# A change to a kernel

A Trainium2 kernel in raw Bass. Each change is traced through the code before it is run; then its result is given, and at the end why.

## The inputs

From the reference program:

~~~python
kernel_name = 'mk_adj_preln_d2_adj_r2_fd6dc4'
~~~

The reference program's inputs, by name, type and shape:

~~~text
x: float32 [8, 1024, 256]
adj: int32 [8, 1024, 1024]
L0_gnn_attn_w: float32 [3, 512]
L0_gnn_attn_b: float32 [3]
L0_gnn_W1: float32 [3, 256, 1024]
L0_gnn_b1: float32 [3, 1024]
L0_gnn_W2: float32 [3, 1024, 256]
L0_gnn_b2: float32 [3, 256]
L0_gnn_g1: float32 [3, 256]
L0_gnn_beta1: float32 [3, 256]
L0_gnn_g2: float32 [3, 256]
L0_gnn_beta2: float32 [3, 256]
L1_gnn_W: float32 [256, 256]
L1_gnn_a: float32 [512, 1]
~~~

## The kernel

This version passes the check below. Parts that the changes do not touch are left out, as marked.

~~~python
import math
from contextlib import ExitStack
import concourse.bass as bass
from concourse import mybir
P = 128
BATCH, N, D = 8, 1024, 256
LAYERS, FF = 3, 1024
NT = N // P
KD = D // P
FT = FF // P
HALF = N // 2
HT = NT // 2
# ... lines 13 to 16 left out
NF = 2 * FT
LAG = 2
GRING = 3
ORDER = [(0, 0), (1, 0), (0, 1), (1, 1), (0, 2), (2, 0), (0, 3), (1, 2), (2, 1), (3, 0), (1, 3), (2, 2),
         (3, 1), (4, 0), (2, 3), (3, 2), (4, 1), (5, 0), (3, 3), (4, 2), (5, 1), (6, 0), (4, 3), (5, 2),
         (7, 0), (6, 1), (7, 1), (6, 2), (7, 2), (5, 3), (6, 3), (7, 3)]
STEPS = len(ORDER)
STEP_OF = {gl: k for k, gl in enumerate(ORDER)}
RAW_AT = {0: 1, 3: 2, 7: 3, 11: 4, 15: 5, 19: 6, 23: 7}
GAT_AT = {5: 0, 8: 1, 12: 2, 16: 3, 20: 4, 24: 5, 28: 6, 29: 7}
LATE = {2, 3, 4, 26, 27, 28}
VERY_LATE = {1, 6, 24}
AHEAD = {11, 15, 19, 23}
END = 24
FREE_FB = {0, 7, 30, 31}
TAIL = {30, 31}
def is_gat(k):
    return ORDER[k][1] == LAYERS
# ... lines 35 to 38 left out
def variant(q):
    return "tail" if q in TAIL else "late" if q in LATE else "very late" if q in VERY_LATE else "ahead" if q in AHEAD else "early"
HALF_CARRY = {0, 7, 30, 31}
RB_CARRY = {0, 30, 31}
CARRY = {0} | {k for k in range(1, STEPS) if is_gat(k - 1) or k in VERY_LATE}
GAT_FFN_LATE = {5}
SUM_AT = {k if k in GAT_FFN_LATE else k + 1: g for k, g in GAT_AT.items() if g < 7}
MAX_FE = {2: (0,), 3: (1,), 4: (2,), 5: (3,), 6: (4,), 7: (5,), 8: (6,), 9: (7,)}
MAX_FC = {2: (0,), 3: (1,), 4: (2,), 5: (3,), 6: (4,), 7: (5, 6), 8: (7,)}
MAX_GX = {2: (0, 1), 3: (2, 3), 4: (4, 5), 5: (6, 7)}
# ... lines 49 to 55 stand in the diff
ALL16 = tuple(range(2 * NT))
TO12 = tuple(range(12))
# ... lines 58 to 61 left out
UNITS_FV = {19: (0, 1), 20: (2, 3), 21: (4, 5), 22: (6, 7), 23: (8, 9), END: (10, 11)}
UNITS_FG = {23: (0, 1), END: (2, 3, 4, 5, 6, 7)}
UNITS_FC = {11: (0, 1), 12: (2, 3), 13: (4, 5), 14: (6, 7), 15: (8, 9), 16: (10, 11), 17: (12, 13, 14, 15)}
# ... lines 65 to 73 stand in the diff
UNITS_G6 = {7: (0, 1), END: (2, 3, 4, 5, 6, 7)}
MAX_GL = {4: (0, 1), 5: (2, 3), 6: (4, 5), 7: (6, 7)}
UNITS_GL = {END: TO12}
# ... lines 77 to 88 stand in the diff
    q = k + 1
    if q >= STEPS:
        return dict(col=None, ct=None, s1=None, sj=None, row={}, units={}, shift={})
    v = variant(q)
    if q == 30:
        return dict(col=None, ct=0, s1=1, sj=1, row=MAX_TA, units=UNITS_TA, shift=SHIFT_TA)
    if q == 31:
        return dict(col=1, ct=2, s1=4, sj=3, row=MAX_TB, units=UNITS_TB, shift=SHIFT_TB)
    if q == 8:
        return dict(col=None, ct=1, s1=3, sj=5, r2=4, row=MAX_F8, units=UNITS_FE, shift=SHIFT_F8)
    if q == 7:
        return dict(col=None, ct=0, s1=1, sj=1, row=MAX_G6, units=UNITS_G6, shift=SHIFT_G6)
    if v == "ahead":
        return dict(col=None, ct=None, s1=None, sj=None, row={}, units=UNITS_GA, shift=SHIFT_GA)
    if v == "early":
        if is_gat(k - 1) and k - 1 in GAT_AT:
            return dict(col=None, ct=1, s1=2, sj=3, row=MAX_GL, units=UNITS_GL, shift=SHIFT_GL)
        if is_gat(k) and k in GAT_AT:
            return dict(col=None, ct=0, s1=1, sj=2, row=MAX_GX, units=UNITS_GE, shift=SHIFT_GE)
        if is_gat(k):
            return dict(col=None, ct=0, s1=2, sj=3, row=MAX_GE, units=UNITS_GE, shift=SHIFT_GE)
        if k in CARRY:
            return dict(col=None, ct=0, s1=1, sj=3, row=MAX_FD, units=UNITS_FE, shift=SHIFT_FE)
        if q + 1 in AHEAD:
            return dict(col=None, ct=0, s1=1, sj=2, row=MAX_FC, units=UNITS_FC, shift=SHIFT_FC)
        return dict(col=None, ct=0, s1=1, sj=2, row=MAX_FE, units=UNITS_FE, shift=SHIFT_FE)
# ... lines 115 to 127 stand in the diff
        return {0: (8, 9, 10, 11), 1: (12, 13), 2: (14, 15)}
    return {0: (12, 13), 1: (14, 15)}
def three_banks(q):
# ... lines 131 to 142 stand in the diff
    x_v = x.rearrange("b (t p) d -> b p t d", p=P)
    out_v = out.rearrange("b (t p) d -> b p t d", p=P)
    adj_v = adj.rearrange("b (t p) n -> b p t n", p=P)
    bb_scratch = nc.dram_tensor("bb_scratch", (LAYERS, D), f32).ap()
    w_scratch = nc.dram_tensor("w_scratch", (LAYERS, P, 4 * 2048), f16).ap()
    ctx = ExitStack()
    with ctx:
        def sb(name, shape, dt=f32):
            return ctx.enter_context(nc.sbuf_tensor(name, shape, dt))
        def ps(name, shape, dt=f32):
            return ctx.enter_context(nc.psum_tensor(name, shape, dt))
        def sem(name):
            return ctx.enter_context(nc.semaphore(name))
# ... lines 156 to 158 left out
        xx = sb("xx", [P, 3, NT, D + 2])
# ... lines 160 to 162 left out
        gT = sb("gT", [P, GRING, 2, HALF], f16)
# ... lines 164 to 169 left out
        aw = sb("aw", [P, LAYERS + 1, 2, D])
        ab = sb("ab", [P, LAYERS])
        nab = sb("nab", [P, LAYERS])
# ... lines 173 to 178 stand in the diff
        identb = sb("identb", [P, P], bf16)
        notib = sb("notib", [P, P], bf16)
        sel = sb("sel", [64, NT, P], bf16)
        sel8 = sb("sel8", [64, NT], bf16)
        cT = sb("cT", [64, P], bf16)
# ... lines 184 to 186 left out
        s1 = sb("s1", [P, NT])
# ... lines 188 to 210 left out
        v2, vn, va = (hTf[:, i * 4 * D:(i + 1) * 4 * D].bitcast(f32).rearrange("p (r d) -> p r d", r=2)
# ... lines 212 to 225 left out
        def row_bank(q):
            return FBB if q in FREE_FB else RB
# ... lines 228 to 235 left out
        FB = [FBB[:, i * HALF:(i + 1) * HALF] for i in range(2)]
        RB = ps("RB", [P, N])
        TH = ps("TH", [P, KD, 2 * P])
        TP = ps("TP", [P, KD, 2 * P])
# ... lines 240 to 245 stand in the diff
        aw0_ready = sem("aw0_ready")
# ... lines 247 to 271 left out
        ct_done = sem("ct_done")
# ... lines 273 to 289 left out
        wv_done = sem("wv_done")
        elu_exp = sem("elu_exp")
        elu_max = sem("elu_max")
# ... lines 293 to 309 left out
        cT_done = sem("cT_done")
        cc_done = sem("cc_done")
        x_done = sem("x_done")
# ... lines 313 to 316 left out
        ptl_done = sem("ptl_done")
# ... lines 318 to 323 stand in the diff
        mul_done = [sem(f"mul_done{i}") for i in range(2)]
# ... lines 325 to 329 left out
        LN1, LN2, LNR, LNG = range(4)
        def layer(k):
            return ORDER[k][1]
        def weight_loads(k):
            ls = [layer(i) for i in range(k + 1) if not is_gat(i)]
# ... lines 335 to 349 left out
        GAT_STEP = {g: STEP_OF[(g, 3)] for g in range(BATCH)}
        block = ctx.enter_context(nc.Block())
        @block.sync
        def _(sp):
# ... lines 354 to 365 left out
            def load_gb(gb, g, beta, l, s):
                sp.dma_start(gb[:, 0, :], g[l].partition_broadcast(P)).then_inc(s, 16)
                sp.dma_start(gb[:, 1, :], beta[l].partition_broadcast(P)).then_inc(s, 16)
# ... lines 369 to 424 left out
            def step(k):
# ... lines 426 to 432 left out
                if k in GAT_AT:
# ... lines 434 to 440 left out
                    else:
                        sp.wait_ge(nms_done, 8 * (GAT_STEP[5] + 1))
# ... lines 443 to 451 left out
                if k in RAW_AT:
                    r = RAW_AT[k]
                    if r >= 3:
                        sp.wait_ge(agg_done, 8 * GAT_STEP[r - 3] + 8)
# ... lines 456 to 490 left out
        def _(pool):
# ... lines 492 to 496 left out
            pool.memset(xx[:, :, :, D:D + 2], 1.0).then_inc(const_ready, 1)
# ... lines 498 to 513 left out
            def ln_rstd(kind, i, j):
                n = 4 * i + j + 1
                c = slice(2 * j, 2 * j + 2)
                pool.wait_ge(st_done[kind], 8 * i + 2 * j + 2)
                pool.tensor_scalar(ve[:, kind, c], mv[:, kind, c, 1], 1.0, EPS,
                                   op0=ALU.mult, op1=ALU.add).then_inc(eps_done[kind], 1)
                pool.tensor_scalar(ng[:, kind, c], mv[:, kind, c, 0], -1.0, 0.0,
                                   op0=ALU.mult, op1=ALU.add).then_inc(eps_done[kind], 1)
                pool.wait_ge(eps_done[kind], 2 * n)
                pool.tensor_tensor(out=rs[:, kind, c], in0=ve[:, kind, c], in1=mhalf[:, :], op=ALU.pow)\
                    .then_inc(pow_done[kind], 1)
                pool.wait_ge(pow_done[kind], n)
                pool.tensor_tensor(out=nb[:, kind, c], in0=ng[:, kind, c], in1=rs[:, kind, c],
                                   op=ALU.mult).then_inc(nb_done[kind], 1)
            def affine(kind, k, t):
                gb, s = ((gb1, gb1_ready), (gb2, gb2_ready))[kind]
                v = xc[:, k % 2, t, :]
                o = (v, xx[:, slot(k), t, 0:D])[kind]
# ... lines 532 to 537 stand in the diff
                    pool.wait_ge(norm_done[kind], n)
                pool.tensor_tensor(out=v, in0=v, in1=gb[:, 0, :], op=ALU.mult).then_inc(mul_done[kind], 1)
                pool.wait_ge(mul_done[kind], n)
                pool.tensor_tensor(out=o, in0=v, in1=gb[:, 1, :], op=ALU.add).then_inc(aff_done[kind], 1)
            def self_edges(g, t):
                pool.wait_ge(nm_done, 8 * g + t + 1)
                d = nm[:, g % 3, t, t * P:(t + 1) * P]
                pool.tensor_tensor(out=d, in0=d, in1=notib[:, :], op=ALU.mult).then_inc(dfix_done, 1)
            def x1_add(g, t):
                if t == 0:
                    pool.wait_ge(x1_ready, 16 * (g + 1))
                pool.wait_ge(aff_done[1], 8 * fi(STEP_OF[(g, 2)]) + t + 1)
# ... lines 550 to 557 stand in the diff
                ln_rstd(LN2, fi(k), 3)
                for t in range(HT, NT):
                    affine(LN2, k, t)
            def ffn_step(k):
                i = fi(k)
                raw, gat = RAW_AT.get(k), GAT_AT.get(k)
                def x1_pair(j):
                    if gat is not None:
# ... lines 566 to 569 left out
                low_first = not (k + 1 in VERY_LATE and raw is not None)
# ... lines 571 to 587 left out
                for n in range(NF):
# ... lines 589 to 596 left out
                    if n == 1:
# ... lines 598 to 601 left out
                        if k in GAT_FFN_LATE:
                            ln_rstd(LNG, gat, 2)
                            ln_rstd(LNG, gat, 3)
                    if raw is not None and early:
# ... lines 606 to 608 left out
                    if gat is not None and early and n in (1, 3, 5, 7):
                        ln_rstd(LNG, gat, n // 2)
                    if n == 12:
                        ln_rstd(LN2, i, 1)
# ... lines 613 to 619 stand in the diff
                if gat == 6:
                    node_sum(gat)
            def gat_step(k):
                g = ORDER[k][0]
                gat = GAT_AT.get(k)
                if gat is not None:
                    i = fi(k - 1)
                    ln_rstd(LN2, i, 2)
                    ln_rstd(LN2, i, 3)
                    for t in range(HT):
                        x1_add(gat, t)
                    affine(LN2, k - 1, 4)
                    affine(LN2, k - 1, 5)
                    final(g, 0)
                    affine(LN2, k - 1, 6)
# ... lines 635 to 654 left out
            def node_sum(g):
                acc = csum[:, g % 2, :]
                v = xx[:, g % 3, :, 0:D]
                for t in range(1, NT):
                    if t == 1 or t % 2 == 0:
                        pool.wait_ge(wv_done, 4 * g + t // 2 + 1)
                    if t > 1:
                        pool.wait_ge(part_done, 7 * g + t - 1)
                    pool.tensor_tensor(out=acc, in0=v[:, 0, :] if t == 1 else acc, in1=v[:, t, :],
                                       op=ALU.add).then_inc(part_done, 1)
            def biases():
# ... lines 666 to 668 left out
                pool.tensor_tensor(out=b2f, in0=b2f, in1=bef, op=ALU.add).then_inc(bb_done, 1)
            def gat_weight():
                gwf = hTf[:, 0:1024].bitcast(f32)
                gwh, gwl = (gw[:, i, :, :].rearrange("p k d -> p (k d)") for i in range(2))
                pool.tensor_scalar(gwf, gwf, W_SCALE, 0.0, op0=ALU.mult, op1=ALU.add).then_inc(gw_step, 1)
# ... lines 674 to 690 left out
        def _(act):
            def normalise(kind, k, t):
                i = fi(k) if kind in (LN1, LN2) else k
                act.wait_ge(nb_done[kind], 4 * i + t // 2 + 1)
# ... lines 695 to 702 left out
                act.activation(dst, src, ACT.Relu if kind in (LNR, LNG) else ACT.Identity,
                               bias=nb[:, kind, t:t + 1], scale=rs[:, kind, t:t + 1])\
                   .then_inc(norm_done[kind], 1)
# ... lines 706 to 708 left out
            def ht_high(k, j):
# ... lines 710 to 712 left out
                if j == 0 and k > 0 and is_gat(k - 1):
                    act.wait_ge(o_ready, 8 * (ORDER[k - 1][0] + 1))
                act.activation(hT[:, 0, :, 2 * P * j:2 * P * (j + 1)], TH[:, :, :], ACT.Copy)\
                   .then_inc(hth_done, 1)
            def gelu(k, n):
                i = NF * fi(k) + n
                f = n % FT
                act.wait_ge(f1_done, i + 1)
                if n == 0:
                    act.wait_ge(b1c_done, layer(k) + 1)
                src = FB[i % 2][:, :]
                act.activation(src, src, ACT.Gelu, bias=b1c[:, layer(k), f:f + 1], scale=1.0 / W_SCALE)\
                   .then_inc(gelu_done, 1)
                act.wait_ge(gelu_done, i + 1)
                if i >= GRING:
                    act.wait_ge(*second_done(i - GRING))
                act.activation(gT[:, i % GRING, 0, :], src, ACT.Copy).then_inc(ghi_done, 1)
            def exps(q, u):
                h, jt = divmod(u, NT)
                act.wait_ge(x_done, 16 * q + u + 1)
                v = pw[:, jt, h * HALF:(h + 1) * HALF]
                act.activation(v, v, ACT.Exp, bias=sj2[:, q % 2, jt:jt + 1]).then_inc(exp_done, 1)
            def r2_copy(q):
                act.wait_ge(row1_done, q + 1)
                if q > 0:
                    act.wait_ge(x_done, 16 * q)
                l = layer(q)
                if l < LAYERS:
                    act.activation(r2s[:, :], RB[:, :], ACT.Identity, bias=nab[:, l:l + 1],
                                   scale=-(1.0 - SLOPE)).then_inc(r2_done, 1)
                else:
                    act.activation(r2s[:, :], RB[:, :], ACT.Copy, scale=-(1.0 - SLOPE)).then_inc(r2_done, 1)
# ... lines 745 to 748 left out
            def gat_pair(g, j):
                act.wait_ge(pt_done, 4 * g + j + 1)
# ... lines 751 to 757 stand in the diff
                act.activation(vn[:, t % 2, :], vn[:, t % 2, :], ACT.Exp).then_inc(elu_exp, 1)
                act.activation(va[:, t % 2, :], v2[:, t % 2, :], ACT.Relu, scale=rden[:, t:t + 1])\
                   .then_inc(elu_max, 1)
            def piece_high(i):
# ... lines 762 to 765 left out
                if i % 2 == 0:
                    for kd in range(KD):
                        c = slice(kd * FF, (kd + 1) * FF)
                        ins = act.activation(hi[:, c], raw[:, c], ACT.Identity, bias=zero1[:, 0:1],
# ... lines 770 to 788 left out
            def closing(k):
                if k + 1 < STEPS:
# ... lines 791 to 803 left out
                    shifts(k, END)
                    done = [u for at, us in tabs["units"].items() if is_gat(k) and at < NT for u in us]
                    for u in range(len(done), NT):
                        exps(k + 1, u)
            def ffn_step(k):
# ... lines 809 to 812 left out
                for t in range(NT):
                    if k in HALF_CARRY:
                        for u in carried(k).get(t, ()):
                            exps(k, u)
                    if raw is not None and k + 1 in VERY_LATE and t % 2 == 1:
# ... lines 818 to 823 stand in the diff
                        r2_copy(k + 1)
                    shifts(k, t)
# ... lines 826 to 845 stand in the diff
                        piece_high(2 * k + n // 12)
                    if tabs["s1"] == 8 + n:
                        r2_copy(k + 1)
                    shifts(k, 8 + n)
                    if raw is not None and early and n in (5, 7, 8, 9):
                        normalise_pair(LNR, raw, (5, 7, 8, 9).index(n))
                    if k + 2 in AHEAD and n == 12:
                        r2_copy(k + 2)
                    if gat is not None and early:
# ... lines 855 to 858 left out
                        if n in (4, 6, 8, 10):
                            gat_pair(gat, n // 2 - 2)
# ... lines 861 to 942 left out
        def _(dve):
            col_count = [0]
            def statistics(kind, i, tiles, src):
                for t in tiles:
                    if 8 * i + t >= 2:
                        dve.wait_ge(st_done[kind], 8 * i + t - 1)
                    dve.bn_stats(st[:, kind, t % 2, :], src[:, t, 0:D]).then_inc(bs_done[kind], 1)
                for t in tiles:
                    dve.wait_ge(bs_done[kind], 8 * i + t + 1)
                    dve.bn_aggr(mv[:, kind, t, :], st[:, kind, t % 2, :]).then_inc(st_done[kind], 1)
# ... lines 953 to 965 left out
            def residual2(k, t):
# ... lines 967 to 971 left out
                ins = dve.scalar_tensor_tensor(out=v, in0=o, scalar=1.0 / W_SCALE, in1=v, op0=ALU.mult,
# ... lines 973 to 978 left out
            def scores(q, t):
                g, l = ORDER[q]
                src = xx[:, g % 3, t, 0:D]
                if l == 0:
                    dve.wait_ge(norm_done[LNR], 8 * g + t + 1)
                elif l == LAYERS:
                    dve.wait_ge(wv_done, 4 * g + t // 2 + 1)
                else:
                    dve.wait_ge(aff_done[1], 8 * fi(STEP_OF[(g, l - 1)]) + t + 1)
                n = scores_made[0]
                scores_made[0] += 1
                if n > 0:
                    dve.wait_ge(si_done, n)
                dve.tensor_tensor_reduce(out=junk[:, 0, :], in0=src, in1=aw[:, l, 0, :], scale=1.0,
                                         scalar=0.0, op0=ALU.mult, op1=ALU.add,
                                         accum_out=sc[:, q % 4, 1, t:t + 1]).then_inc(si_done, 1)
                if n > 0:
                    dve.wait_ge(sc_done, n)
                dve.tensor_tensor_reduce(out=junk[:, 1, :], in0=src, in1=aw[:, l, 1, :], scale=1.0,
                                         scalar=0.0, op0=ALU.mult, op1=ALU.add,
                                         accum_out=sc[:, q % 4, 0, t:t + 1]).then_inc(sc_done, 1)
            scores_made = [0]
            def col(ins):
# ... lines 1002 to 1016 left out
            def cT_copy(q):
                dve.wait_ge(ct_done, q + 1)
                dve.tensor_copy(cT[:, :], TPb[0:64, 0:P]).then_inc(cT_done, 1)
            def constants(q):
# ... lines 1021 to 1027 left out
                dve.wait_ge(col_step, col(ins))
# ... lines 1029 to 1054 left out
            def score(q, u):
# ... lines 1056 to 1059 left out
                dve.scalar_tensor_tensor(out=pw[:, jt, half], in0=r2s[:, half],
                                         scalar=sj8[:, q % 2, jt:jt + 1],
                                         in1=b,
                                         op0=ALU.max, op1=ALU.add).then_inc(x_done, 1)
# ... lines 1064 to 1068 left out
            def g_low(k, n):
                i = NF * fi(k) + n
                dve.wait_ge(ghi_done, i + 1)
                dve.tensor_tensor(out=gT[:, i % GRING, 1, :], in0=FB[i % 2][:, :], in1=gT[:, i % GRING, 0, :],
                                  op=ALU.subtract).then_inc(glo_odd if n % 2 else glo_even, 1)
# ... lines 1074 to 1089 left out
            def gat_edges(g):
# ... lines 1091 to 1094 left out
                for t in range(NT):
                    d = nm[:, g % 3, t, t * P:(t + 1) * P]
                    dve.scalar_tensor_tensor(out=d, in0=ident[:, :], scalar=dgm[:, t:t + 1], in1=d,
                                             op0=ALU.mult, op1=ALU.add).then_inc(dg_step, 1)
# ... lines 1099 to 1106 left out
            def elu_a(k, t):
# ... lines 1108 to 1116 left out
                dve.scalar_tensor_tensor(out=den[:, t:t + 1], in0=e, scalar=float(N), in1=o[:, D:D + 1],
                                         op0=ALU.mult, op1=ALU.add).then_inc(den_done, 1)
                dve.scalar_tensor_tensor(out=v2[:, t % 2, :], in0=csum[:, g % 2, :], scalar=e,
                                         in1=o[:, 0:D], op0=ALU.mult, op1=ALU.add)\
                   .then_inc(ob_free, 1)
                dve.wait_ge(den_done, n)
                dve.reciprocal(rden[:, t:t + 1], den[:, t:t + 1]).then_inc(rden_done, 1)
                dve.wait_ge(rden_done, 8 * k + t + 1)
# ... lines 1125 to 1137 stand in the diff
                               nm2[:, 6144:8192].bitcast(f16))
                if i % 2 == 0:
                    for kd in range(KD):
                        c = slice(kd * FF, (kd + 1) * FF)
                        ins = dve.scalar_tensor_tensor(out=lo[:, c], in0=raw[:, c], scalar=g1s[:, 1 + i // 2, kd:kd + 1],
                                                       in1=hi[:, c], op0=ALU.mult, op1=ALU.subtract)
                else:
                    ins = dve.scalar_tensor_tensor(out=lo, in0=raw, scalar=W_SCALE, in1=hi, op0=ALU.mult,
# ... lines 1146 to 1165 left out
            def prepare(k, at):
                tabs = prep_tables(k)
                tile_scores(k, at)
                if tabs["col"] == at:
                    columns(k + 1)
                if tabs["ct"] == at:
                    cT_copy(k + 1)
                    constants(k + 1)
                mask_rows(k + 1, tabs["row"].get(at, ()))
# ... lines 1175 to 1192 left out
            def ffn_step(k):
# ... lines 1194 to 1196 left out
                for t in range(NT):
                    if t in (4, 6):
                        ht_low(k, t // 2 - 2)
                    if t == 7:
                        prepare(k, 7)
                        g_low(k, 0)
                    residual1(k, t)
                    if t < 7:
                        prepare(k, t)
                    for u in carried(k).get(t, ()):
                        score(k, u)
                    if raw is not None and not early:
                        if t % 2 == 0:
                            raw_statistics(raw, t // 2)
                        edges(raw, t)
                    if k == 0 and t in (3, 5, 6):
# ... lines 1213 to 1221 stand in the diff
                        if n == 0:
                            gat_statistics(gat, 2)
                            gat_statistics(gat, 3)
                        if n in (1, 5):
                            ht_low(k, 2 + n // 5)
                        if n in (1, 2, 3, 5):
# ... lines 1228 to 1235 stand in the diff
                        ht_low(k, 2 + n // 4)
                    if k < 2 and n == 7:
# ... lines 1238 to 1240 left out
                    if n == 8:
# ... lines 1242 to 1247 stand in the diff
                            columns(k + 2)
# ... lines 1249 to 1252 left out
                    if n == 14 and k in SUM_AT and k not in GAT_FFN_LATE:
                        gat_sum(SUM_AT[k])
# ... lines 1255 to 1258 left out
                    if raw is not None:
                        if not early:
                            if n < 4:
                                scores(RAW_STEP[raw], 2 * n)
# ... lines 1263 to 1265 left out
                        else:
# ... lines 1267 to 1271 left out
                            if n >= 8:
                                scores(RAW_STEP[raw], n - 8)
                    if gat is not None and early:
# ... lines 1275 to 1280 left out
                        if n == 13 and gat == 6:
# ... lines 1282 to 1289 stand in the diff
                if k in GAT_FFN_LATE:
                    unit_scores(k, END)
                for t in range(HT, NT):
                    residual2(k, t)
                if k not in GAT_FFN_LATE:
                    unit_scores(k, END)
                statistics2(k, 2)
                statistics2(k, 3)
                if k in GAT_FFN_LATE:
# ... lines 1299 to 1301 left out
                if k + 2 in AHEAD:
                    mask_rows(k + 2, MAX_AHEAD[END])
                elif nxt is not None and k + 3 not in AHEAD:
                    if k in GAT_FFN_LATE:
                        scores(nxt, 0)
                        scores(nxt, 1)
                    scores(nxt, 2)
                    scores(nxt, 3)
            def gat_step(k):
                gat = GAT_AT.get(k)
                for t in range(NT):
# ... lines 1313 to 1323 stand in the diff
                    if k == 30 and t < 2:
                        scores(31, 4 + 2 * t)
                        scores(31, 5 + 2 * t)
                    prepare(k, t)
                    if not early_units:
                        for u in carried(k).get(t, ()):
                            score(k, u)
                    for u in prep_tables(k)["units"].get(t, ()):
                        score(k + 1, u)
                    if k == 29 and t == 3:
# ... lines 1334 to 1340 stand in the diff
                    for t in range(HT):
                        scores(GAT_STEP[gat], t)
                    return
                if k == 6:
                    finish(k)
                    tile_scores(k, END)
# ... lines 1347 to 1350 left out
            def w0_low(m):
# ... lines 1352 to 1354 left out
                if m < KD:
                    dve.scalar_tensor_tensor(out=wb[:, 1, c], in0=raw[:, c], scalar=g1s[:, 0, m:m + 1],
                                             in1=wb[:, 0, c], op0=ALU.mult, op1=ALU.subtract).then_inc(w0_lo, 1)
# ... lines 1358 to 1366 left out
            dve.memset(zero1[:, :], 0.0).then_inc(zero_done, 1)
# ... lines 1368 to 1373 left out
            for j in range(NT // 2):
                scores(0, 2 * j)
                scores(0, 2 * j + 1)
                if j == 1:
                    dve.wait_ge(wct_done, 1)
                    dve.tensor_copy(wc[:, :], THf[:, 0:LAYERS * (FT + 2 * KD)]).then_inc(wc_done, 1)
                    dve.wait_ge(wc_done, 1)
                    dve.tensor_scalar(g1s[:, :, :], g1c, W_SCALE, None, ALU.mult).then_inc(g1s_done, 1)
# ... lines 1382 to 1390 left out
            dve.wait_ge(aw_ready, 16 * LAYERS)
# ... lines 1392 to 1397 left out
        def _(pe):
            th_after, tp_after = [], []
# ... lines 1400 to 1430 left out
            def transpose_h(k, j):
                pe.wait_ge(norm_done[LN1], 8 * fi(k) + 2 * j + 2)
                if th_after:
                    pe.wait_ge(*th_after[-1])
# ... lines 1435 to 1485 left out
            def transpose_c(q):
# ... lines 1487 to 1491 left out
                tp_after.append((cT_done, q + 1))
            def spread(v, done, bank):
                for t in range(NT):
                    ins = mm(bank[:, t * P:(t + 1) * P], sel[32 * v:32 * v + 32, t, :],
                             cT[32 * v:32 * v + 32, :], True, True)
# ... lines 1497 to 1510 stand in the diff
                else:
                    pe.wait_ge(r2_done, q + 1)
                spread(0, rowj_done, row_bank(q))
            def unit(q, u):
                h, jt = divmod(u, NT)
                b = score_bank(q, u)
                if u == 0 and q in FREE_FB:
                    pe.wait_ge(r2_done, q + 1)
                elif u == 0:
# ... lines 1520 to 1522 left out
                if b == "TH" and th_after:
# ... lines 1524 to 1535 stand in the diff
                ins.then_inc(mt_done, 1)
                if b == "TH":
                    th_after.append((x_done, 16 * q + u + 1))
                elif b == "TP":
                    tp_after.append((x_done, 16 * q + u + 1))
            def gat_transpose(g, j):
# ... lines 1542 to 1546 left out
                                           ident[:, :])
                ins.then_inc(pt_done, 1)
# ... lines 1549 to 1557 stand in the diff
                        mm(o, v[:, 0, kd, rows], gw[:, 0, kd, :], kd == 0, False)
# ... lines 1559 to 1565 stand in the diff
                else:
                    pe.wait_ge(wv_done, 4 * g + 4)
# ... lines 1568 to 1570 left out
                else:
                    for jt in range(NT):
                        ins = mm(TPf[:, 0:D], onesf[:, :], xx[:, g % 3, jt, 0:D], jt == 0, jt == NT - 1)
                ins.then_inc(cs_done, 1)
                tp_after.append((csc_done, g + 1))
            def prepare(k, at):
                tabs = prep_tables(k)
                if tabs["ct"] == at:
                    transpose_c(k + 1)
                if tabs["s1"] == at:
                    spread_s1(k + 1)
                if tabs["sj"] == at:
                    spread_sj(k + 1)
                for u in tabs["units"].get(at, ()):
                    unit(k + 1, u)
            def ffn_step(k):
                gat = GAT_AT.get(k)
                early = gat is not None and k not in GAT_FFN_LATE
                for t in range(NT):
# ... lines 1590 to 1596 left out
                    prepare(k, t)
# ... lines 1598 to 1601 left out
                for n in range(NF):
                    prepare(k, 8 + n)
                    if k + 2 in AHEAD:
# ... lines 1605 to 1607 left out
                            spread_s1(k + 2)
# ... lines 1609 to 1616 stand in the diff
                        transpose_h(k, 3)
                    if k < 2 and n == 6:
                        bias_product(1 + k)
                    if early and n in (6, 8, 10, 12):
                        gat_product(gat, (n - 6) // 2)
                    if early and n in (3, 5, 7, 9):
                        gat_transpose(gat, (n - 3) // 2)
                    if k in SUM_AT and n == (14 if k in GAT_FFN_LATE else 13):
                        gat_colsum(SUM_AT[k])
                    if n + LAG < NF:
                        hidden(k, n + LAG)
                    second(k, n)
                prepare(k, END)
            def gat_step(k):
# ... lines 1631 to 1639 stand in the diff
                        if t >= 4:
                            gat_transpose(gat, t - 4)
# ... lines 1642 to 1645 left out
                if gat is not None:
                    gat_product(gat, 3)
                prepare(k, END)
# ... lines 1649 to 1651 left out
            n = LAYERS * (FT + 2 * KD)
            pe.wait_ge(rows_ready, 16 * 3)
            pe.transpose(THf[:, 0:n], st1[0:n, 1920:2048], ident[0:n, 0:n]).then_inc(wct_done, 1)
# ... lines 1655 to 1669 left out
def kernel(**inputs):
# ... lines 1671 to 1676 left out
    for name in _INS:
        a = _np.ascontiguousarray(inputs[name])
        arrays[f"in_{name}"] = a
        args.append(nc.dram_tensor(f"in_{name}", a.shape, _mybir.dt.from_np(a.dtype),
                                   kind="ExternalInput").ap())
# ... lines 1682 to 1685 left out
~~~

## The check

Each version is built for the chip and then run in the instruction-level simulator with its race detector on. The run must end, and the outputs must be finite and agree with the reference within bounds. A version can fail by a data race, a semaphore race, a deadlock, NaN or inf, wrong values, a read of memory that it has not written, or a refusal by the build. The simulator fills memory that was never written with NaN and refuses most reads of bytes that still belong to an earlier tile. The race detector takes semaphore waits and drains, with what follows from them, as order. Queue order serves between TensorE's matmuls and transposes, except in the row-tile case below; on another engine it does not order a compute instruction's write after an earlier compute instruction's read, whatever the distance. It also counts as data races, when nothing orders them, two engines on one PSUM bank and 32-partition quadrant, reads included; two matmuls from different row tiles of one tiling mode into one bank and quadrant; and two Pool instructions in which different Q7 cores both read or both write the same 16 partitions, the cores being counted from each operand's start partition. A wait on an engine's compute instruction covers its earlier compute instructions. Most reads of SBUF or PSUM bytes last written under another tensor's name are refused, padding included.

## Change 1, to the kernel above

~~~diff
--- before.py
+++ after.py
@@ -49,7 +49,7 @@
 MAX_FD = {3: (0, 1), 4: (2,), 5: (3, 4), 6: (5,), 7: (6, 7)}
 MAX_FL = {7: (0, 1), 8: (2, 3), 9: (4,), 10: (5, 6), 11: (7,)}
 MAX_FV = {15: (0, 1), 16: (2, 3), 17: (4, 5), 18: (6, 7)}
-MAX_FG = {19: (0, 1), 20: (2, 3), 21: (4, 5), 22: (6, 7)}
+MAX_FG = {20: (0, 1), 21: (2, 3), 22: (4, 5), 23: (6, 7)}
 MAX_GE = {3: (0,), 4: (1, 2), 5: (3, 4), 6: (5, 6), 7: (7,)}
 MAX_AHEAD = {21: (0,), 22: (1, 2), 23: (3, 4), END: (5, 6, 7)}
 ALL8 = tuple(range(NT))
@@ -65,9 +65,9 @@
 MAX_TA = {1: (0,), 2: (1, 2), 3: (3, 4), 4: (5,), 5: (6,), 6: (7,)}
 SHIFT_TA = {4: (0, 1), 5: (2, 3), END: (4, 5, 6, 7)}
 UNITS_TA = {6: (0, 1), 7: (2, 3), END: (4, 5, 6, 7)}
-MAX_TB = {3: (0,), 4: (1, 2), 5: (3, 4), 6: (5, 6), 7: (7,)}
-SHIFT_TB = {6: (0, 1), 7: (2, 3), END: (4, 5, 6, 7)}
-UNITS_TB = {7: (0, 1), END: (2, 3, 4, 5, 6, 7)}
+MAX_TB = {3: (0, 1, 2, 3), 4: (4, 5), 5: (6, 7)}
+SHIFT_TB = {4: (0, 1), 5: (2, 3), 6: (4, 5), 7: (6, 7)}
+UNITS_TB = {6: (0, 1), 7: (2, 3), END: (4, 5, 6, 7, 8, 9, 10, 11)}
 MAX_F8 = {5: (0, 1), 6: (2, 3), 7: (4, 5), 8: (6,), 9: (7,)}
 MAX_G6 = {2: (0,), 3: (1, 2, 3), 4: (4,), 5: (5, 6), 6: (7,)}
 SHIFT_G6 = {4: (0, 1), 5: (2, 3), END: (4, 5, 6, 7)}
@@ -77,12 +77,12 @@
 SHIFT_GL = {6: (0, 1), 7: (2, 3), END: (4, 5, 6, 7)}
 UNITS_GE = {END: TO12}
 UNITS_GA = {4: (0, 1), 5: (2, 3), 6: (4, 5), 7: (6, 7), END: (8, 9, 10, 11)}
-SHIFT_FE = {6: (0, 1), 7: (2, 3), 11: (4,), 12: (5,), 13: (6,), 14: (7,)}
+SHIFT_FE = {6: (0, 1), 7: (2,), 10: (3,), 11: (4,), 12: (5,), 13: (6,), 14: (7,)}
 SHIFT_F8 = {7: (0,), 8: (1,), 9: (2,), 10: (3,), 12: (4, 5), 13: (6, 7)}
 SHIFT_FL = {10: (0, 1), 11: (2, 3), 13: (4,), 14: (5,), 15: (6,), 16: (7,)}
 SHIFT_FV = {18: (0, 1), 19: (2, 3), 20: (4, 5), 21: (6, 7)}
-SHIFT_FG = {21: (0, 1), 22: (2, 3), END: (4, 5, 6, 7)}
-SHIFT_FC = {6: (0, 1), 7: (2, 3), 10: (4,), 11: (5,), 12: (6,), 13: (7,)}
+SHIFT_FG = {22: (0, 1), 23: (2, 3), END: (4, 5, 6, 7)}
+SHIFT_FC = {6: (0, 1), 7: (2,), 10: (3,), 11: (4,), 12: (5,), 13: (6,), 14: (7,)}
 SHIFT_GE = {6: (0, 1), 7: (2, 3), END: (4, 5, 6, 7)}
 SHIFT_GA = {0: (0, 1), 1: (2, 3), 2: (4, 5), 3: (6, 7)}
 def prep_tables(k):
@@ -115,13 +115,17 @@
     if v == "late":
         return dict(col=3, ct=4, s1=5, sj=6, row=MAX_FL, units=UNITS_FL, shift=SHIFT_FL)
     if k in GAT_FFN_LATE:
-        return dict(col=15, ct=16, s1=17, sj=18, row=MAX_FG, units=UNITS_FG, shift=SHIFT_FG)
+        return dict(col=16, ct=17, s1=18, sj=19, row=MAX_FG, units=UNITS_FG, shift=SHIFT_FG)
     if not is_gat(k):
         return dict(col=None, ct=12, s1=13, sj=14, row=MAX_FV, units=UNITS_FV, shift=SHIFT_FV)
     return dict(col=END, ct=END, s1=END, sj=END, row={END: ALL8}, units={END: TO12}, shift={END: ALL8})
 def carried(k):
     if k not in CARRY:
         return {}
+    if k == 30:
+        return {1: (8, 9, 10, 11), 2: (12, 13, 14, 15)}
+    if k == 31:
+        return {0: (12, 13, 14, 15)}
     if k in HALF_CARRY:
         return {1: (8, 9, 10, 11), 2: (12, 13), 3: (14, 15)}
     if k - 1 in GAT_FFN_LATE:
@@ -131,12 +135,16 @@
     return q > 0 and q not in CARRY and not is_gat(q - 1) and q - 1 not in GAT_AT
 def score_bank(q, u):
     if q in RB_CARRY:
+        if q == 30 and u > 11:
+            return ("TH", "R1", "R0", "TH")[u - 12]
         return ("TH", "TP")[u % 2] if u in (8, 9, 12, 13) else ("R0", "R1")[u % 2]
     if q in CARRY and u in (8, 9, 12, 13, 14, 15):
         return ("TH", "TP")[u % 2]
     if three_banks(q):
         return ("R0", "R1", "TH")[u % 3]
     return ("R0", "R1")[u % 2]
+def same_bank(q, u):
+    return max((v for v in range(u) if score_bank(q, v) == score_bank(q, u)), default=None)
 def build(nc, x, adj, attn_w, attn_b, W1, b1, W2, b2, g1, beta1, g2, beta2, gatW, gata, out):
     f32, f16, bf16, i32 = mybir.dt.float32, mybir.dt.float16, mybir.dt.bfloat16, mybir.dt.int32
     ALU, ACT = mybir.AluOpType, mybir.ActivationFunctionType
@@ -173,6 +181,7 @@
         wc = sb("wc", [P, LAYERS * (FT + 2 * KD)])
         g1s = sb("g1s", [P, LAYERS, KD])
         zero1 = sb("zero1", [P, 1])
+        warm1 = sb("warm1", [P, 1])
         onesf = sb("onesf", [P, P])
         gw = sb("gw", [P, 2, KD, D], f16)
         ident = sb("ident", [P, P])
@@ -240,6 +249,8 @@
         THf = TH[:, :, :].rearrange("p a b -> p (a b)")
         TPf = TP[:, :, :].rearrange("p a b -> p (a b)")
         TPb = TPf.bitcast(bf16)
+        def product_bank(g, j):
+            return RB[:, HALF * (j % 2):HALF * (j % 2 + 1)] if g == 0 else THf
         BANK = {"TH": THf, "TP": TPf, "R0": RB[:, 0:HALF], "R1": RB[:, HALF:N]}
         const_ready = sem("const_ready")
         aw_ready = sem("aw_ready")
@@ -318,6 +329,7 @@
         csc_done = sem("csc_done")
         elu_min = sem("elu_min")
         elu_sum = sem("elu_sum")
+        less_one = sem("less_one")
         eps_done = [sem(f"eps_done{i}") for i in range(4)]
         pow_done = [sem(f"pow_done{i}") for i in range(4)]
         nb_done = [sem(f"nb_done{i}") for i in range(4)]
@@ -532,6 +544,10 @@
                 n = 8 * fi(k) + t + 1
                 if t == 0:
                     pool.wait_ge(s, 32 * (fi(k) + 1))
+                    if kind == LN2 and layer(k) == LAYERS - 1:
+                        pool.tensor_scalar(gb[:, 1, :], gb[:, 1, :], 1.0, -1.0, op0=ALU.mult, op1=ALU.add)\
+                            .then_inc(less_one, 1)
+                        pool.wait_ge(less_one, ORDER[k][0] + 1)
                 if kind == LN1:
                     pool.wait_ge(ht_done, 4 * fi(k) + t // 2 + 1)
                 else:
@@ -550,8 +566,12 @@
                 v = x1_of(g)[:, t, :]
                 pool.tensor_tensor(out=v, in0=v, in1=xx[:, g % 3, t, 0:D], op=ALU.add).then_inc(x1_done, 1)
             def final(g, t):
-                pool.wait_ge(elu_sum, 8 * g + t + 1)
+                n = 8 * g + t + 1
                 v = x1_of(g)[:, t, :]
+                pool.wait_ge(elu_exp, n)
+                pool.tensor_tensor(out=v, in0=v, in1=vn[:, t % 2, :], op=ALU.add).then_inc(elu_sum, 1)
+                pool.wait_ge(elu_max, n)
+                pool.wait_ge(elu_sum, n)
                 pool.tensor_tensor(out=v, in0=v, in1=va[:, t % 2, :], op=ALU.add).then_inc(o_ready, 1)
             def tail(k):
                 ln_rstd(LN2, fi(k), 2)
@@ -613,7 +633,7 @@
                     if n == 13:
                         affine(LN2, k, 0)
                         affine(LN2, k, 1)
-                    if n == (9 if k in GAT_FFN_LATE else 5) and k in SUM_AT:
+                    if n == (9 if k in GAT_FFN_LATE else 7) and k in SUM_AT:
                         node_sum(SUM_AT[k])
                 affine(LN2, k, 2)
                 affine(LN2, k, 3)
@@ -751,7 +771,7 @@
                 act.activation(xgT_of(g, j)[:, 0, :, :], TP[:, :, :], ACT.Copy).then_inc(pth_done, 1)
             def gat_values(g, j):
                 act.wait_ge(wh_done, 4 * g + j + 1)
-                act.activation(xx[:, g % 3, 2 * j:2 * j + 2, 0:D], THf[:, :].rearrange("p (a d) -> p a d", a=2),
+                act.activation(xx[:, g % 3, 2 * j:2 * j + 2, 0:D], product_bank(g, j).rearrange("p (a d) -> p a d", a=2),
                                ACT.Copy, scale=1.0 / W_SCALE).then_inc(wv_done, 1)
             def elu(g, t):
                 act.wait_ge(elu_min, 8 * g + t + 1)
@@ -818,6 +838,8 @@
                         normalise_pair(LNR, raw, t // 2)
                     if t in (4, 6):
                         ht_high(k, t // 2 - 2)
+                    if t == 6:
+                        act.activation(warm1[:, :], zero1[:, :], ACT.Gelu)
                     if t in (2, 4, 6):
                         normalise_pair(LN1, k, t // 2 - 1)
                     if tabs.get("r2", tabs["s1"]) == t and (t > 1 or k in CARRY):
@@ -826,20 +848,21 @@
                     if t == 7 and k in GAT_FFN_LATE:
                         normalise_pair(LNG, gat, 0)
                 for n in range(NF):
-                    if n != 2 or k in GAT_FFN_LATE:
+                    if n != 2:
                         gelu(k, n)
                     if n == 1:
                         ht_high(k, 2)
-                        if k not in GAT_FFN_LATE:
-                            gelu(k, 2)
+                        if k in GAT_FFN_LATE:
+                            gat_pair(gat, 0)
+                        gelu(k, 2)
                         normalise_pair(LN1, k, 3)
                     if k in GAT_FFN_LATE:
-                        if n in (1, 2, 3, 5):
+                        if n in (2, 3, 5):
                             gat_pair(gat, (1, 2, 3, 5).index(n))
                         if n in (1, 2, 3):
                             normalise_pair(LNG, gat, n)
-                        if n in (2, 3, 5, 6):
-                            gat_values(gat, (2, 3, 5, 6).index(n))
+                        if n in (3, 4, 5, 7):
+                            gat_values(gat, (3, 4, 5, 7).index(n))
                     if n == (4 if k in GAT_FFN_LATE else 3):
                         ht_high(k, 3)
                     if k < 2 and n in (5, 12):
@@ -1125,13 +1148,6 @@
                 dve.wait_ge(ob_free, bank_uses(k) + t + 1)
                 dve.tensor_scalar(vn[:, t % 2, :], v2[:, t % 2, :], rden[:, t:t + 1], 0.0, ALU.mult,
                                   ALU.min).then_inc(elu_min, 1)
-            def elu_b(k, t):
-                n = 8 * ORDER[k][0] + t + 1
-                dve.wait_ge(elu_exp, n)
-                dve.wait_ge(elu_max, n)
-                dve.scalar_tensor_tensor(out=va[:, t % 2, :], in0=vn[:, t % 2, :], scalar=-1.0,
-                                         in1=va[:, t % 2, :], op0=ALU.add, op1=ALU.add)\
-                   .then_inc(elu_sum, 1)
             def piece_low(i):
                 dve.wait_ge(piece_hi, i + 1)
                 raw, hi, lo = (nm2[:, 0:4096].bitcast(f32), nm2[:, 4096:6144].bitcast(f16),
@@ -1213,9 +1229,8 @@
                         w0_low((3, 5, 6).index(t))
                     if k in GAT_FFN_LATE and t in (5, 6):
                         gat_statistics(gat, t - 5)
+                g_low(k, 1)
                 for n in range(NF):
-                    if n > 0:
-                        g_low(k, n)
                     if k == 0 and n == 1:
                         w0_low(3)
                     if k in GAT_FFN_LATE:
@@ -1228,8 +1243,8 @@
                             gat_low(gat, (1, 2, 3, 5).index(n))
                         if n == 6:
                             gat_edges(gat)
-                        if n in (3, 4, 6, 7):
-                            j = (3, 4, 6, 7).index(n)
+                        if n in (4, 5, 6, 8):
+                            j = (4, 5, 6, 8).index(n)
                             scores(GAT_STEP[gat], 2 * j)
                             scores(GAT_STEP[gat], 2 * j + 1)
                     if n in (1, 4) and k not in GAT_FFN_LATE:
@@ -1242,6 +1257,8 @@
                         for t in range(HT):
                             residual2(k, t)
                     unit_scores(k, 8 + n)
+                    if 1 <= n < NF - 1:
+                        g_low(k, n + 1)
                     prepare(k, 8 + n)
                     if k + 2 in AHEAD:
                         if n == 8:
@@ -1282,8 +1299,8 @@
                             gat_edges(7)
                         if n >= 8:
                             scores(GAT_STEP[gat], n - 8)
-                    if k + 2 in AHEAD and n in (1, 3, 5, 7):
-                        scores(k + 2, n // 2)
+                    if k + 2 in AHEAD and n in (4, 5, 6, 7):
+                        scores(k + 2, n - 4)
                     if nxt is not None and n >= 14 and k + 2 not in AHEAD and k + 3 not in AHEAD \
                             and k not in GAT_FFN_LATE:
                         scores(nxt, n - 14)
@@ -1313,11 +1330,9 @@
                     if gat is not None and t >= 5:
                         gat_low(gat, t - 5)
                     elu_a(k, t)
-                    if t >= 1:
-                        elu_b(k, t - 1)
                     if gat is not None and t in (1, 2, 4, 5):
                         gat_statistics(gat, (1, 2, 4, 5).index(t))
-                    early_units = (k == 6 and t == 2) or (k in HALF_CARRY and t != 2)
+                    early_units = (k == 6 and t == 2) or (k in HALF_CARRY and (t != 2 or k == 30))
                     if early_units:
                         for u in carried(k).get(t, ()):
                             score(k, u)
@@ -1334,7 +1349,6 @@
                         gat_sum(6)
                     if k == 30 and t == 6:
                         gat_sum(7)
-                elu_b(k, NT - 1)
                 if gat is not None:
                     gat_low(gat, 3)
                     finish(k)
@@ -1497,14 +1511,15 @@
                 ins.then_inc(done, 1)
             def spread_s1(q):
                 pe.wait_ge(cT_done, q + 1)
+                if q == GAT_STEP[0]:
+                    pe.wait_ge(wv_done, 4)
                 if q > 0:
                     pe.wait_ge(x_done, 16 * q - (4 if q - 1 in CARRY and q - 1 not in RB_CARRY else 0))
                 spread(1, row1_done, RB)
             def spread_sj(q):
                 if q in FREE_FB:
-                    if q == 0:
-                        pe.wait_ge(cT_done, 1)
-                    else:
+                    pe.wait_ge(cT_done, q + 1)
+                    if q > 0:
                         pe.wait_ge(max_done, 8 * q)
                         pe.wait_ge(glo_even, NF // 2 * fi(q))
                         pe.wait_ge(glo_odd, NF // 2 * fi(q))
@@ -1524,12 +1539,8 @@
                     pe.wait_ge(*th_after[-1])
                 elif b == "TP":
                     pe.wait_ge(*tp_after[-1])
-                elif three_banks(q):
-                    if u >= 3:
-                        pe.wait_ge(x_done, 16 * q + u - 2)
-                elif u >= 2:
-                    ring = (10, 11, 14, 15) if q in RB_CARRY else (10, 11) if q in CARRY else ()
-                    pe.wait_ge(x_done, 16 * q + (u - 3 if u in ring else u - 1))
+                elif same_bank(q, u) is not None:
+                    pe.wait_ge(x_done, 16 * q + same_bank(q, u) + 1)
                 for i in range(HT):
                     ins = mm(BANK[b][:, i * P:(i + 1) * P], nms[:, HT * h + i, jt * P:(jt + 1) * P],
                              identb[:, :], True, True)
@@ -1549,9 +1560,14 @@
                 tp_after.append((ptl_done, 4 * g + j + 1))
             def gat_product(g, j):
                 pe.wait_ge(ptl_done, 4 * g + j + 1)
-                pe.wait_ge(*th_after[-1])
+                if g > 0:
+                    pe.wait_ge(*th_after[-1])
+                elif j < 2:
+                    pe.wait_ge(x_done, 16 * GAT_STEP[0])
+                else:
+                    pe.wait_ge(wv_done, j - 1)
                 for i in range(2):
-                    o = THf[:, i * D:(i + 1) * D]
+                    o = product_bank(g, j)[:, i * D:(i + 1) * D]
                     rows = slice(i * P, (i + 1) * P)
                     for kd in range(KD):
                         v = xgT_of(g, j)
@@ -1559,7 +1575,8 @@
                         mm(o, v[:, 0, kd, rows], gw[:, 1, kd, :], False, False)
                         ins = mm(o, v[:, 1, kd, rows], gw[:, 0, kd, :], False, kd == KD - 1)
                 ins.then_inc(wh_done, 1)
-                th_after.append((wv_done, 4 * g + j + 1))
+                if g > 0:
+                    th_after.append((wv_done, 4 * g + j + 1))
             def gat_colsum(g):
                 if g < 7:
                     pe.wait_ge(part_done, 7 * g + 7)
@@ -1609,8 +1626,8 @@
                         if n == 12:
                             spread_sj(k + 2)
                     if k in GAT_FFN_LATE:
-                        if n in (1, 2, 4, 5):
-                            gat_product(gat, (1, 2, 4, 5).index(n))
+                        if n in (2, 3, 4, 6):
+                            gat_product(gat, (2, 3, 4, 6).index(n))
                         if n in (0, 1, 2, 4):
                             gat_transpose(gat, (0, 1, 2, 4).index(n))
                     if n == (3 if k in GAT_FFN_LATE else 2):
@@ -1631,9 +1648,12 @@
                 gat = GAT_AT.get(k)
                 for t in range(NT):
                     aggregate(k, t)
-                    prepare(k, t)
+                    if k != 30 or t != 2:
+                        prepare(k, t)
                     for u in carried(k).get(t, ()):
                         unit(k, u)
+                    if k == 30 and t == 2:
+                        prepare(k, t)
                     if gat is not None:
                         if t >= 5:
                             gat_product(gat, t - 5)
~~~

### Trace

1. Hunks in diff order.
 - Tables: `MAX_FG`, the TB tables (step q=31), `SHIFT_FE`, `SHIFT_FC`, `SHIFT_FG`.
 - `prep_tables`: the q=6 row moves one slot later.
 - `carried`, `score_bank`, `same_bank`: units of q=30 and q=31, banks TH/R0/R1.
 - New SBUF `warm1`, `product_bank` (RB for g=0), semaphore `less_one`.
 - Pool: beta minus one in `affine`, the sum in `final`, `node_sum` slot 5 to 7.
 - ACT: bank of `gat_values`, a Gelu into `warm1`, new order in step 5.
 - DVE: `elu_b` removed, `g_low` one ahead, step-5 scores moved.
 - PE: waits in `spread_s1`, `spread_sj`, `unit`, `gat_product`; slots of step 5; order at k=30, t=2.

2. `warm1`. `act.activation(warm1[:, :], zero1[:, :], ACT.Gelu)` writes 4 bytes per partition that nothing reads. `zero1` is memset by DVE with `zero_done` at the start, and ACT's `piece_high` uses it as a bias. Two writes of `warm1` are a step apart, with `act.wait_ge(gelu_done, i + 1)` between them, and that wait covers the earlier one. No ACT wait on `zero_done` is printed, but step 0 reaches t=6 only after DVE work that follows the memset.

3. Beta minus one. The branch runs for LN2 of layer 2, once per step, at t=0. Layer-2 steps are 4, 7, 11, 15, 19, 23, 27, 28 with g=0..7 in order, so `less_one` counts 1..8 and `ORDER[k][0] + 1` matches. `gb` is loaded afresh each step (`32 * (fi(k) + 1)`), so the -1 does not accumulate. The wait precedes the first read. Does the shift upset the GAT branch? Its layer norm removes a constant over features, and `x1_add` carries the -1 into the output, where exp(v)+relu needs it. The value closes.

4. `final` and the removed `elu_b`. Pool adds `vn`, then waits `elu_max` and `elu_sum`, adds `va` and raises `o_ready`. `elu_exp` n=8g+t+1 orders the read of `vn`. Who holds back the `vn` write for t+2? ACT's `elu` waits only `elu_min`, so in the passing code the overwrite of `va[:, t % 2, :]` against Pool's read had to be ordered through the DVE instruction that raises `elu_min`, which is the `vn` write itself. Pool now reads `vn` before that `va` read, so the same chain covers it. Next use of hT: `o_ready, 8 * (g + 1)`. No new gap.

5. RB products, g=0, step 5. j=0,1 wait `x_done` 96 = 16*6, all units of q=5 read. j=2 waits `wv_done` 1, j=3 waits 2: each half is freed by the ACT read two back. Halves are separate banks, so PE on one and ACT on the other is legal. `spread_s1(6)` waits `wv_done` 4. TH no longer carries these, so `transpose_h(k, 3)` waits on the previous TH user. Closed.

6. Step 5 order. ACT n=1: gelu(1), ht_high(2), gat_pair(0), gelu(2), then LNG pair 1. gat_pair(0) needs the PE transpose at n=0; gelu(2) needs hidden(2), issued in PE n=0. PE's transpose(1) at n=1 needs LNG pair 1, which follows gelu(2). No cycle. Values at n=3,4,5,7 follow products at 2,3,4,6; scores at 4,5,6,8 follow; `col=16` (n=8) comes after the last scores.

7. `g_low(n+1)` before `prepare(8+n)`. It needs gelu(n+1), which for n > 1 comes after ACT's `shifts(k, 8+n)`. So a shift must not need a row masked at the same slot. FE: row 3 at 5, shift 10; row 7 at 9, shift 14. FC: row 7 at 8, shift 14. FV: rows 6,7 at 18, shift 21. FG: rows 0,1 at 20, shift 22; rows 2,3 at 21, shift 23. Closed.

8. FG units. `MAX_FG` now ends at `23: (6, 7)` while `UNITS_FG` still has `23: (0, 1)`. Unit 0 of q=6 overwrites R0, half of the row bank that `mask_rows` reads. At n=15 DVE runs `unit_scores(k, 8 + n)` before `prepare(k, 8 + n)`. If `unit_scores` takes the units of its own slot, DVE waits for a unit that PE cannot issue until rows 6,7 are masked. Its body and the u==0 wait are left out. `gat_step` spells out the same-slot loop instead of calling it, which hints that it lags. Open.

9. `same_bank`. Two banks: u-2 gives +1 = u-1, as before. Three banks: u-2. Carried u=10: prior R0 is 6, giving 7 = u-3. q=30: u=12 TH after u=8, u=13 R1 after 11, u=14 R0 after 10, u=15 TH after 12. Before q=0, u=8 in TH, unit 7 waited for DVE's unit 5, later than the `wc` copy from TH. Closed.

10. q=30 in step 30. PE t=2 issues units 12..15 and then `prepare`; DVE does the same, since `early_units` holds for k=30. `spread_s1(31)` at t=4 waits `x_done` 496. `spread_sj(31)` waits `cT_done` 32. All of q=30's units are scored by t=2. Closed.

11. q=31 units. `UNITS_TB` now scores 8..11 at END of step 30, and `carried(31)` is `{0: (12, 13, 14, 15)}`. Who exponentiates 8..11? `closing(30)`: the printed loop `for u in range(len(done), NT)` stops at NT and so gives none of 8..11. k=31 stays in `HALF_CARRY = {0, 7, 30, 31}`, whose printed ACT form is `for u in carried(k).get(t, ()): exps(k, u)`; that would now yield 12..15 only. Units 8..11 formerly came from `carried(31)[1]`. ACT's `gat_step` is left out, and no hunk alters it or `HALF_CARRY`.

12. What follows if ACT's gat step goes by `carried`: `exp_done` ends step 31 four short. An `aggregate(31, 4)` that waits on the full count for half 1 never starts, DVE's `elu_a` waits on it, and Pool's `final` never raises `o_ready`. The run would stop there. An ACT loop that names units 8..15 by t instead would be unharmed.

13. Weighing. Races look closed: RB by `wv_done`, `vn` by `o_ready`. Two count mismatches remain, and both end in a wait that is never met: q=6 rows against units at slot 23, and, with stronger printed support, q=31 exponentials 8..11, which no printed ACT line now issues. The deciding bodies are left out, so a pass stays possible, but a hang is the likelier forecast.

Verdict before the run: it deadlocks (chance of passing: 42 in 100).

### Result

The version passed the check. It also gave the right result on a Trainium2 chip.

## Why change 1 passed

A near version failed with a data race:

~~~text
RaceCondition: Single-core race (core 0)
WRITE(cT) without proper synchronization with prior op READ(cT) which is PE instruction #12330, but this WRITE is only synchronized with PE instructions through #12320.
Prior Instruction I-34184 :  PE Matmult out=[dt.float32@FBB_set+128:[[1024, 128], [1, 128]]] in=[dt.bfloat16@cT_set:[[128, 32], [1, 128]], dt.bfloat16@sel_set+128:[[1024, 32], [1, 128]]] start_tensor_calc=True stop_tensor_calc=True tile_size=(32, 128) tile_position=(0, 0) 
Current Instruction I-19174 : DVE TensorCopy wait:S[ct_done]>=32 out=[dt.bfloat16@cT_set:[[128, 64], [1, 128]]] in=[dt.bfloat16@TP_set:[[1024, 64], [1, 128]]]  update:S[cT_done]++1
~~~

From that version to this one:

~~~diff
--- before.py
+++ after.py
@@ -1519,7 +1519,6 @@
             def spread_sj(q):
                 if q in FREE_FB:
-                    if q == 0:
-                        pe.wait_ge(cT_done, 1)
-                    else:
+                    pe.wait_ge(cT_done, q + 1)
+                    if q > 0:
                         pe.wait_ge(max_done, 8 * q)
                         pe.wait_ge(glo_even, NF // 2 * fi(q))
~~~

The fragile place is q=31, whose table has `ct=2, s1=4, sj=3`: `spread_sj(31)` comes one slot before `spread_s1(31)`, so the `cT_done` wait in `spread_s1` comes too late for it. For q=7 and q=30, `s1` and `sj` share a slot and `spread_s1` runs first.

In the earlier kernel the cover was accidental. At k=30, t=2, PE issued `transpose_c(31)`, which appends `(cT_done, q + 1)` to `tp_after`, and then carried unit 13 in bank TP, whose `pe.wait_ge(*tp_after[-1])` waited for `cT_done` 32. This change issues the carried units before `prepare` and puts unit 13 in R1, so that wait no longer stands between the transpose and the spread.

The line that now orders it is `pe.wait_ge(cT_done, q + 1)`. Without it, the near version's DVE copy, `wait:S[ct_done]>=32` (that is `cT_copy(31)`), is ordered only after PE through #12320, while a matmul into `FBB_set` reading `cT` is #12330; it comes after the transpose that `ct_done` 32 stands for, and the only printed matmuls from `cT` into `FBB` after that transpose are those of `spread_sj(31)`; the offset +128 makes it the one with t=1. The rule, from the check: a wait on an engine's compute instruction covers its earlier compute instructions, not later ones. The spread could also have read stale coefficients.

The trace in hindsight. Steps 11 to 13 went wrong. Step 11 took the loop `for u in carried(k).get(t, ()): exps(k, u)` from ACT's `ffn_step` as the form for step 31, which is a GAT step, and concluded that units 8..11 lose their exponentials.

Printed code spoke against this: `UNITS_GA`, with `END: (8, 9, 10, 11)`, scores units through 11, `closing` stops at `NT`, which is 8, and the default `carried` begins at 12. In that existing pattern, the exponentials of units 8..11 must already come from something other than `carried` or the printed loop of `closing`. So `carried` alone was no proof of a missing count, and the hang in steps 12 and 13 did not follow.

Step 8's same-slot deadlock was left open as a suspicion, yet was weighed as a fault; the passing run shows no such hang. Step 10 quoted `spread_sj(31)` waiting `cT_done` 32 but never asked why that wait was added, nor saw that `sj=3` precedes `s1=4` and that moving unit 13 out of TP removed the old wait.

To carry over. When a change moves a matmul to another bank or reorders it around a transpose, check whether its old bank wait also ordered a later reader of a shared operand such as `cT`, and whether that reader now has its own wait.
